# Shorter ELU for the layer-1 heads, and the first layer-2 weight split moved to the Pool engine

A Trainium2 kernel in raw Bass, reviewed for correctness before it was run.

## The reference

~~~python
import numpy as np
import jax
import jax.numpy as jnp
def _softmax(x, axis=-1):
    return jax.nn.softmax(x, axis=axis)
def _gelu(x):
    return jax.nn.gelu(x, approximate=True)
def _silu(x):
    return jax.nn.silu(x)
def _sigmoid(x):
    return jax.nn.sigmoid(x)
def _layernorm(x, axis=-1, eps=1e-05):
    m = jnp.mean(x, axis=axis, keepdims=True)
    v = jnp.var(x, axis=axis, keepdims=True)
    return (x - m) / jnp.sqrt(v + eps)
def _scatter_add(tgt, idx, src, axis=0):
    return tgt.at[idx].add(src)
def _segment_sum(src, seg, n):
    return jax.ops.segment_sum(src, seg, n)
kernel_name = 'mk_gps_d1_gnn_r8_5b1157'
def setup_inputs(seed: int=0):
    np.random.seed(seed)
    _w = jnp.asarray
    def _rec_inputs():
        import jax
        import jax.numpy as jnp
        _gk = jax.random.key(seed)
        x = -0.0002221 + 1 * jax.random.normal(jax.random.fold_in(_gk, 1), (1250, 768), jnp.float32)
        src = jax.random.randint(jax.random.fold_in(_gk, 2), (40000,), 0, 1250, jnp.int32)
        dst = jax.random.randint(jax.random.fold_in(_gk, 3), (40000,), 0, 1250, jnp.int32)
        _o = jnp.argsort(dst, stable=True)
        src = src[_o]
        dst = dst[_o]
        edge_type_3 = jax.random.randint(jax.random.fold_in(_gk, 12), (40000,), 0, 3, jnp.int32)
        return (x, src, dst, edge_type_3)
    x, src, dst, edge_type_3 = _rec_inputs()
    def _L0_gnn_setup():
        import jax, jax.numpy as jnp
        import numpy as np
        NEG_SLOPE = 0.2
        EPS = 1e-16
        N_NODES = 4096
        N_EDGES = 20000
        DIM = 768
        HEADS1 = 4
        OUT1 = DIM // HEADS1
        HEADS2 = 1
        OUT2 = DIM
        N_REL = 3
        def rgat_conv(x, W, q, k, b, src, dst, etype, heads, out_ch, n_nodes):
            xr = jnp.einsum('nd,rdf->rnf', x, W)
            oi = xr[etype, dst]
            oj = xr[etype, src]
            qi = oi @ q
            kj = oj @ k
            alpha = jax.nn.leaky_relu(qi + kj, NEG_SLOPE)
            m = jax.ops.segment_max(alpha, dst, num_segments=n_nodes)
            e = jnp.exp(alpha - m[dst])
            z = jax.ops.segment_sum(e, dst, num_segments=n_nodes)
            a = e / (z[dst] + EPS)
            msg = (a[:, :, None] * oj.reshape(-1, heads, out_ch)).reshape(-1, heads * out_ch)
            out = jax.ops.segment_sum(msg, dst, num_segments=n_nodes)
            return out + b
        key = jax.random.key(seed)
        ks = jax.random.split(key, 12)
        s = 0.02
        return {'x': jax.random.normal(ks[0], (N_NODES, DIM), dtype=jnp.float32), 'edge_index': jax.random.randint(ks[1], (2, N_EDGES), 0, N_NODES, dtype=jnp.int64), 'edge_type': jax.random.randint(ks[2], (N_EDGES,), 0, N_REL, dtype=jnp.int64), 'W1': jax.random.normal(ks[3], (N_REL, DIM, HEADS1 * OUT1), dtype=jnp.float32) * s, 'q1': jax.random.normal(ks[4], (HEADS1 * OUT1, HEADS1), dtype=jnp.float32) * s, 'k1': jax.random.normal(ks[5], (HEADS1 * OUT1, HEADS1), dtype=jnp.float32) * s, 'b1': jnp.zeros((HEADS1 * OUT1,), dtype=jnp.float32), 'W2': jax.random.normal(ks[6], (N_REL, DIM, HEADS2 * OUT2), dtype=jnp.float32) * s, 'q2': jax.random.normal(ks[7], (HEADS2 * OUT2, HEADS2), dtype=jnp.float32) * s, 'k2': jax.random.normal(ks[8], (HEADS2 * OUT2, HEADS2), dtype=jnp.float32) * s, 'b2': jnp.zeros((HEADS2 * OUT2,), dtype=jnp.float32)}
    _L0_gnn_all = _L0_gnn_setup()
    _L0_gnn_in = {k: v for k, v in _L0_gnn_all.items() if k in ('W1', 'q1', 'k1', 'b1', 'W2', 'q2', 'k2', 'b2')}
    del _L0_gnn_all
    def _L0_mix_setup():
        import jax, jax.numpy as jnp
        import numpy as np
        H = 12
        D = 64
        EPS = 1e-06
        def _phi(x):
            return jnp.where(x > 0, x + 1.0, jnp.exp(x))
        key = jax.random.key(seed)
        k1, k2, k3 = jax.random.split(key, 3)
        B, N, C = (4, 1024, 768)
        x = jax.random.normal(k1, (B, N, C), dtype=jnp.float32)
        W_qkv = jax.random.normal(k2, (C, 3 * C), dtype=jnp.float32) * C ** (-0.5)
        b_qkv = jnp.zeros((3 * C,), dtype=jnp.float32)
        W_out = jax.random.normal(k3, (C, C), dtype=jnp.float32) * C ** (-0.5)
        b_out = jnp.zeros((C,), dtype=jnp.float32)
        return {'x': x, 'W_qkv': W_qkv, 'b_qkv': b_qkv, 'W_out': W_out, 'b_out': b_out}
    _L0_mix_all = _L0_mix_setup()
    _L0_mix_in = {k: v for k, v in _L0_mix_all.items() if k in ('W_qkv', 'b_qkv', 'W_out', 'b_out')}
    del _L0_mix_all
    def _L0_ffn_setup():
        import jax, jax.numpy as jnp
        import numpy as np
        ACT_SCALE = 0.02
        W_SCALE = 0.01
        EFF_SCALE = ACT_SCALE * W_SCALE
        B, S, D, M = (8, 512, 768, 768)
        key = jax.random.key(seed)
        kx, kw, kb = jax.random.split(key, 3)
        x = jax.random.normal(kx, (B, S, D), dtype=jnp.float32)
        weight_t = jax.random.randint(kw, (D, M), -128, 128, dtype=jnp.int32).astype(jnp.int8)
        bias = jax.random.normal(kb, (M,), dtype=jnp.float32)
        return {'x': x, 'weight_t': weight_t, 'bias': bias}
    _L0_ffn_all = _L0_ffn_setup()
    _L0_ffn_in = {k: v for k, v in _L0_ffn_all.items() if k in ('weight_t', 'bias')}
    del _L0_ffn_all
    return {'x': x, 'src': src, 'dst': dst, 'edge_type_3': edge_type_3, 'L0_gnn_W1': _L0_gnn_in['W1'], 'L0_gnn_q1': _L0_gnn_in['q1'], 'L0_gnn_k1': _L0_gnn_in['k1'], 'L0_gnn_b1': _L0_gnn_in['b1'], 'L0_gnn_W2': _L0_gnn_in['W2'], 'L0_gnn_q2': _L0_gnn_in['q2'], 'L0_gnn_k2': _L0_gnn_in['k2'], 'L0_gnn_b2': _L0_gnn_in['b2'], 'L0_mix_W_qkv': _L0_mix_in['W_qkv'], 'L0_mix_b_qkv': _L0_mix_in['b_qkv'], 'L0_mix_W_out': _L0_mix_in['W_out'], 'L0_mix_b_out': _L0_mix_in['b_out'], 'L0_ffn_weight_t': _L0_ffn_in['weight_t'], 'L0_ffn_bias': _L0_ffn_in['bias']}
def reference(x, src, dst, edge_type_3, L0_gnn_W1, L0_gnn_q1, L0_gnn_k1, L0_gnn_b1, L0_gnn_W2, L0_gnn_q2, L0_gnn_k2, L0_gnn_b2, L0_mix_W_qkv, L0_mix_b_qkv, L0_mix_W_out, L0_mix_b_out, L0_ffn_weight_t, L0_ffn_bias):
    import jax
    import jax.numpy as jnp
    def _L0_gnn_ref(x, edge_index, edge_type, W1, q1, k1, b1, W2, q2, k2, b2):
        import jax, jax.numpy as jnp
        import numpy as np
        NEG_SLOPE = 0.2
        EPS = 1e-16
        N_NODES = 4096
        N_EDGES = 20000
        DIM = 768
        HEADS1 = 4
        OUT1 = DIM // HEADS1
        HEADS2 = 1
        OUT2 = DIM
        N_REL = 3
        def rgat_conv(x, W, q, k, b, src, dst, etype, heads, out_ch, n_nodes):
            xr = jnp.einsum('nd,rdf->rnf', x, W)
            oi = xr[etype, dst]
            oj = xr[etype, src]
            qi = oi @ q
            kj = oj @ k
            alpha = jax.nn.leaky_relu(qi + kj, NEG_SLOPE)
            m = jax.ops.segment_max(alpha, dst, num_segments=n_nodes)
            e = jnp.exp(alpha - m[dst])
            z = jax.ops.segment_sum(e, dst, num_segments=n_nodes)
            a = e / (z[dst] + EPS)
            msg = (a[:, :, None] * oj.reshape(-1, heads, out_ch)).reshape(-1, heads * out_ch)
            out = jax.ops.segment_sum(msg, dst, num_segments=n_nodes)
            return out + b
        src, dst = (edge_index[0], edge_index[1])
        n = x.shape[0]
        h = rgat_conv(x, W1, q1, k1, b1, src, dst, edge_type, HEADS1, OUT1, n)
        h = jax.nn.elu(h)
        out = rgat_conv(h, W2, q2, k2, b2, src, dst, edge_type, HEADS2, OUT2, n)
        return out
    def _L0_mix_ref(x, W_qkv, b_qkv, W_out, b_out):
        import jax, jax.numpy as jnp
        import numpy as np
        H = 12
        D = 64
        EPS = 1e-06
        def _phi(x):
            return jnp.where(x > 0, x + 1.0, jnp.exp(x))
        B, N, C = x.shape
        qkv = x @ W_qkv + b_qkv
        qkv = qkv.reshape(B, N, 3, H, D).transpose(2, 0, 3, 1, 4)
        q, k, v = (qkv[0], qkv[1], qkv[2])
        qf = _phi(q)
        kf = _phi(k)
        kv = jnp.einsum('bhnd,bhne->bhde', kf.astype(jnp.float32), v.astype(jnp.float32)).astype(v.dtype)
        y_num = jnp.einsum('bhnd,bhde->bhne', qf, kv)
        z = kf.astype(jnp.float32).sum(axis=2)
        y_den = jnp.einsum('bhnd,bhd->bhn', qf, z.astype(qf.dtype))
        y_den = jnp.maximum(y_den[..., None], EPS)
        y = (y_num / y_den).transpose(0, 2, 1, 3).reshape(B, N, C)
        return y @ W_out + b_out
    def _L0_ffn_ref(x, weight_t, bias):
        import jax, jax.numpy as jnp
        import numpy as np
        ACT_SCALE = 0.02
        W_SCALE = 0.01
        EFF_SCALE = ACT_SCALE * W_SCALE
        B, S, D, M = (8, 512, 768, 768)
        orig_shape = x.shape
        x_flat = x.reshape(-1, orig_shape[-1])
        x_int8 = jnp.clip(jnp.round(x_flat / ACT_SCALE), -128, 127).astype(jnp.int8)
        acc_i32 = jnp.matmul(x_int8, weight_t, preferred_element_type=jnp.int32)
        out = acc_i32.astype(jnp.float32) * jnp.float32(EFF_SCALE) + bias
        return out.reshape(orig_shape[:-1] + (M,))
    edge_index = jnp.stack([src, dst])
    xn = _layernorm(x, axis=-1)
    x = x + _L0_gnn_ref(xn, edge_index, edge_type_3, L0_gnn_W1, L0_gnn_q1, L0_gnn_k1, L0_gnn_b1, L0_gnn_W2, L0_gnn_q2, L0_gnn_k2, L0_gnn_b2) + _L0_mix_ref(xn[None], L0_mix_W_qkv, L0_mix_b_qkv, L0_mix_W_out, L0_mix_b_out)[0]
    x = x + _L0_ffn_ref(_layernorm(x, axis=-1)[None], L0_ffn_weight_t, L0_ffn_bias)[0]
    return x
_drawn_inputs = setup_inputs
def setup_inputs(seed=0):
    import zlib
    import numpy as np
    out = dict(_drawn_inputs(seed))
    spreads = {'L0_gnn_b1': (0.0, 0.1),
     'L0_gnn_b2': (0.0, 0.1),
     'L0_mix_b_qkv': (0.0, 0.1),
     'L0_mix_b_out': (0.0, 0.1)}
    factors = {'L0_gnn_W1': 4.827, 'L0_gnn_q1': 8.0, 'L0_gnn_k1': 8.0, 'L0_gnn_q2': 8.0, 'L0_gnn_k2': 8.0}
    for name, (base, spread) in spreads.items():
        noise = np.random.default_rng([zlib.crc32(name.encode()), seed]).standard_normal(out[name].shape)
        drawn = base * np.exp(spread * noise) if base else spread * noise
        out[name] = jnp.asarray(drawn.astype(out[name].dtype))
    for name, factor in factors.items():
        out[name] = (out[name] * factor).astype(out[name].dtype)
    return out
~~~

## The kernel before

This version passed the check below.

Parts that the change does not touch are left out, as marked.

~~~python
from contextlib import ExitStack
import concourse.bass as bass
from concourse import mybir
F32 = mybir.dt.float32
F16 = mybir.dt.float16
BF16 = mybir.dt.bfloat16
I32 = mybir.dt.int32
I8 = mybir.dt.int8
U16 = mybir.dt.uint16
ALU = mybir.AluOpType
ACT = mybir.ActivationFunctionType
AX = mybir.AxisListType
ds = bass.ds
P = 128
N = 1250
D = 768
E = 40000
R = 3
H = 4
HD = D // H
K6 = D // P
NB = -(-N // P)
NPAD = NB * P
TAIL = N - (NB - 1) * P
WD = 42
WK = WD * R
NW = -(-N // WD)
ND = NW * WD
DB = 3 * WD
NDB = ND // DB
DTAIL = N - (NDB - 1) * DB
ET = 125
NT = E // ET
CW = 384
XH = HD + 1
# ... lines 36 to 38 left out
EARLY = 5
PARTS = ((4, NDB), (0, 4))
BLOCKS = [b for b0, b1 in PARTS for b in range(b0, b1)]
NRG = 4
ROWS = ((0, 4), (4, 8), (8, NB))
RG = NPAD // NRG
BIG = -1e30
GW = 2 * DB
WN = 14
NWN = ND // WN
KN = WN * R
QN = NB * KN
NTAB = 96
GN = GW // WN
NG = ND // GW
M2_0 = 1
KEEP = 9984
WT_TILES = 2 * R * K6
PW = 25
PRE = 6
PM = 3 * K6
S0 = PRE * PM
SW = 2 * PM
S1 = S0 + SW * NW
LO_AT = (3, 8, 13, 18, 23, 28)
CT_EARLY = 7
TT = 5
TG = 2 * TT
UNITS = ((0, 4), (4, 7), (7, 10))
RR = 4
NTP = NT + 8
MAXG = 2 * -(-NT // TT) - 1
WU = WD // WN
NWP = NWN // 2
AW = P + 2
A_STEP = 4096
MAGIC = 12582912.0
SPLIT = 16.0
def build(nc, x, src, dst, et, W1, q1, k1, b1, W2, q2, k2, b2, Wqkv, bqkv, Wo, bo, wf, bf, W1t, W2t, out):
    ctx = ExitStack()
    with ctx:
        def sem(name):
            return ctx.enter_context(nc.semaphore(name))
# ... lines 82 to 133 left out
        X = place("X", [P, NB, D], F32, 67584)
        KF = place("KF", [P, NB, D], F32, 98304)
        V = place("V", [P, NB, K6, P + 1], F32, 129024)
        QF = place("QF", [P, K6, NPAD], F32, 98304)
# ... lines 138 to 177 left out
        CT = place("CT", [P, NWN, NB, R, WN], U16, 118464)
# ... lines 179 to 245 left out
        ps = ctx.enter_context(nc.psum_tensor("ps", [P, 8, 512], F32))
        ps16 = ps[:, :, :].bitcast(F16)
        psb = ps[:, :, :].bitcast(BF16).rearrange("p b n -> p (b n)")
        def scratch(name, shape, dt):
            return nc.dram_tensor(name, shape, dt, kind="Internal").ap()
# ... lines 251 to 402 left out
        CH = chunks()
        NE = 2 * NB + 2 * R * NB
# ... lines 405 to 413 left out
        W_K, W_V, W_S, W_Q = 0, NB, 3 * NB, 3 * NB + 3
        NHQ = 2 * K6
# ... lines 416 to 427 left out
        C_Q, C_O, C_X = 4, 6, 8
# ... lines 429 to 736 left out
        def _(pool):
# ... lines 738 to 772 left out
            def rstd_part(j, n, mean_var, out, rows=P, factor=1.0):
                pool.wait_ge(mv_done, n + 1)
                if factor == 1.0:
                    pool.tensor_tensor(vare[0:rows, j, :], mean_var[0:rows, 1:2], cst[0:rows, 0:1], ALU.add).then_inc(vare_done, 1)
                else:
                    pool.tensor_scalar(vare[0:rows, j, :], mean_var[0:rows, 1:2], 1e-5, factor ** -2, ALU.add, ALU.mult).then_inc(vare_done, 1)
                pool.wait_ge(vare_done, n + 1)
                pool.tensor_tensor(out[0:rows, :], vare[0:rows, j, :], cst[0:rows, 1:2], ALU.pow).then_inc(rstd_done, 1)
            def bias_parts():
# ... lines 782 to 784 left out
                pool.wait_ge(ob_step, 1)
                pool.tensor_tensor(kres[:, :], kbias[:, :], ksplit[:, 0, :], ALU.subtract).then_inc(ob_step, 1)
                pool.wait_ge(ob_step, 2)
                pool.tensor_copy(ksplit[:, 1, :], kres[:, :]).then_inc(ob_step, 1)
                pool.wait_ge(ob_step, 3)
                pool.tensor_tensor(kbias[:, :], kres[:, :], ksplit[:, 1, :], ALU.subtract).then_inc(ob_step, 1)
                pool.wait_ge(ob_step, 4)
                pool.tensor_copy(ksplit[:, 2, :], kbias[:, :]).then_inc(ob_step, 1)
            bias_parts()
            for n in range(NB):
                j = n % 4
                pool.wait_ge(mv_done, n + 1)
                if n >= 4:
                    pool.wait_ge(ln_done, n - 3)
                pool.tensor_tensor(nmr[:, j, :], cst[:, 4:5], mv[:, j, 0:1], ALU.subtract).then_inc(nmr_done, 1)
                rstd_part(n % 2, n, mv[:, j, :], rstd[:, j, :])
                pool.wait_ge(rstd_done, n + 1)
# ... lines 802 to 829 left out
            pool.wait_ge(qk_ready, 68)
            pool.tensor_tensor(qk[:, :, 1, :].rearrange("p k (t h) -> p k t h", t=2), qkn[:, :, :, :], qk[:, :, 0, :].rearrange("p k (t h) -> p k t h", t=2), ALU.subtract).then_inc(qk_ready, 1)
            pool.tensor_tensor(qk2[:, :, 1, :], qkn2[:, :, :], qk2[:, :, 0, :], ALU.subtract).then_inc(qk_ready, 1)
            pool.wait_ge(bias_in, 64)
            pool.tensor_tensor(ocol[:, :], ocol[:, :], o2col[:, :], ALU.add).then_inc(ob_step, 1)
            pool.tensor_tensor(bq1[:, :], bq_col[:, :], ones[:, 0:K6], ALU.add)
            pool.tensor_tensor(nbq[:, :], cst[:, 4:4 + K6], bq_col[:, :], ALU.subtract).then_inc(bq_done, 1)
            pool.memset(one3[:, :], 1.0)
            pool.wait_ge(ob_step, 6)
            pool.tensor_copy(osplit[:, 0, :], ocol[:, :]).then_inc(ob_step, 1)
            pool.wait_ge(ob_step, 7)
            pool.tensor_tensor(o2col[:, :], ocol[:, :], osplit[:, 0, :], ALU.subtract).then_inc(ob_step, 1)
            pool.wait_ge(ob_step, 8)
            pool.tensor_copy(osplit[:, 1, :], o2col[:, :]).then_inc(ob_step, 1)
            pool.wait_ge(ob_step, 9)
            pool.tensor_tensor(ocol[:, :], o2col[:, :], osplit[:, 1, :], ALU.subtract).then_inc(ob_step, 1)
            pool.wait_ge(ob_step, 10)
            pool.tensor_copy(osplit[:, 2, :], ocol[:, :]).then_inc(ob_step, 1)
            pool.tensor_copy(bsplit[:, 0, :], bcol[:, :]).then_inc(bf_step, 1)
            pool.wait_ge(bf_step, 1)
            pool.tensor_tensor(bres[:, :], bcol[:, :], bsplit[:, 0, :], ALU.subtract).then_inc(bf_step, 1)
            pool.wait_ge(bf_step, 2)
            pool.tensor_copy(bsplit[:, 1, :], bres[:, :]).then_inc(bf_step, 1)
            pool.wait_ge(bf_step, 3)
            pool.tensor_tensor(bcol[:, :], bres[:, :], bsplit[:, 1, :], ALU.subtract).then_inc(bf_step, 1)
            pool.wait_ge(bf_step, 4)
            pool.tensor_copy(bsplit[:, 2, :], bcol[:, :]).then_inc(bf_step, 1)
            with pool.Fori(W_V + 8, NWP) as w:
                codes_of(w)
            pool.wait_ge(ct_ev, NWP + 1)
            pool.memset(sel[:, :, :, :, :], 0.0).then_inc(sel_done, 1)
            pool.wait_ge(sel_done, 1)
            for h in range(H):
                for u in range(WU):
                    last = pool.affine_select(out=sel[:, h, u, :, :], in_=sel[:, h, u, :, :], compare_op=ALU.not_equal, fill=1.0, base=-(R * H + h),
                                              pattern=[[-H, R], [0, WN]], channel_multiplier=1)
            last.then_inc(sel_done, 1)
            for j in range(4):
                pool.wait_ge(oa_out[j], 16 * (2 * NB // 4))
            for j in range(2):
                pool.wait_ge(mb_out[j], 16 * NW // 2)
            pool.wait_ge(mk_step, H * NW)
            pool.wait_ge(mt_tr, NW)
            pool.wait_ge(g_done, 11 * NB)
            for j in range(2):
                pool.memset(pf[j][:, ND:ND + 4], 0.0)
            pool.memset(xrh[0][:, :, :, HD:HD + 1].rearrange("p r b o -> p (r b) o"), 1.0).then_inc(one_done, 1)
            pool.wait_ge(g_done, 12 * NB)
            pool.memset(xrh[1][:, :, :, HD:HD + 1].rearrange("p r b o -> p (r b) o"), 1.0).then_inc(one_done, 1)
            pool.wait_ge(mm_done, H * R * NB + 2)
            pool.memset(xt_hi[:, :, ND:NPAD], 0.0)
            pool.memset(xt_lo[:, :, ND:NPAD], 0.0).then_inc(pad_done, 1)
            pool.wait_ge(tq_st, 32)
            pool.memset(x2[0][:, :, 2 * D:2 * D + 1], 1.0)
            for j in range(2):
                pool.memset(ph2[j][:, GW:GW + 4], 0.0)
                pool.memset(pl2[j][:, GW:GW + 4], 0.0).then_inc(one_done, 1)
            def p_low(g, r, ss):
                for j in range(2):
                    n = H * R * NB + (g * R + r) * NB + 2 * ss + j
                    pool.wait_ge(phi_done, n - U2 + 1)
                    pool.wait_ge(mm_done, n + 1)
                    pool.tensor_tensor(pl2[j][:, 0:GW], p2[j][:, :], ph2[j][:, 0:GW], ALU.subtract).then_inc(plo_done, 1)
            p_low(0, 0, 0)
            pool.wait_ge(g_done, 18 * NB)
            for r in range(1, R):
                pool.memset(x2[r][:, :, 2 * D:2 * D + 1], 1.0).then_inc(one_done, 1)
            for g in range(NG):
                for r in range(R):
                    if g < NG - 1 or r == 0:
                        with pool.Fori(1 if g == 0 and r == 0 else 0, NB // 2) as ss:
                            p_low(g, r, ss)
                    else:
                        for ss in range(NB // 2):
                            p_low(g, r, ss)
                            for b in stats_of(r, ss):
                                rstd_part(b % 2, NB + b, fmv[:, b, :], frstd[:, b, :], DB, 50.0)
# ... lines 907 to 909 left out
        def _(act):
            def w_hi_part(c):
                act.wait_ge(w_in[c % 2], 16 * loads_to(c))
                if c >= 2:
                    weights_free(act, c - 2)
                act.activation(w_hi[c % 2][:, :, :], wst[c % 2][:, :, :], ACT.Copy).then_inc(w_hi_done, 1)
            def normalise(p):
                for n in (2 * p, 2 * p + 1):
# ... lines 918 to 933 left out
            def keys(n, bank, j):
                act.activation(ev_m[j][:, :], ps[:, bank, 0:CW], ACT.Relu, scale=-1.0).then_inc(kv_m, 1)
                act.wait_ge(kv_m, n + 1)
                act.activation(ev_m[j][:, :], ev_m[j][:, :], ACT.Exp, scale=-1.0).then_inc(kv_e, 1)
# ... lines 938 to 993 left out
            def exponential(n):
                g, q = n % NRG, n // NRG
                act.wait_ge(q_done, n + 1)
                if n >= NRG:
                    act.wait_ge(q_out, n - NRG + 1)
                act.activation(q_m[g][:, :], ps[:, g, 0:RG], ACT.Relu, bias=nbq[:, q:q + 1], scale=-1.0).then_inc(q_mm, 1)
                act.wait_ge(q_mm, n + 1)
                act.activation(q_m[g][:, :], q_m[g][:, :], ACT.Exp, scale=-1.0).then_inc(q_ee, 1)
# ... lines 1002 to 1028 left out
            for g, (b0, b1) in enumerate(ROWS):
                act.wait_ge(kr_done, g + 1)
                act.activation(kq[:, b0 * P:b1 * P], ps[0:2 * R * H, g, 0:(b1 - b0) * P], ACT.Copy).then_inc(kr_out, 1)
            act.wait_ge(kc_free, 1)
            act.activation(kcol_leak[:, :, :], kcol[:, :, R * H:2 * R * H], ACT.Copy, scale=0.2).then_inc(kl_done, 1)
# ... lines 1034 to 1051 left out
            def mask(w):
# ... lines 1053 to 1059 left out
                act.activation(mt[w % 2][:, :, :].rearrange("p a (u k) -> p u a k", u=WU),
                               CT[:, WU * w:WU * w + WU, :, :, :].rearrange("p u a r d -> p u a (r d)"),
                               ACT.Relu, bias=cst[:, 3:4], scale=BIG).then_inc(mt_done, 1)
            def mask_out(w):
                o = 1024 * mask_bank(w)
# ... lines 1065 to 1068 left out
                act.activation(mb[w % 2][0:WK, :], psb[0:WK, o:o + ND], ACT.Copy).then_inc(mb_done, 1)
            mask(0)
            node_values(2)
            mask_out(0)
            mask(1)
            node_values(3)
            for w in range(NW):
                if w >= 1:
                    mask_out(w)
                    if w + 1 < NW:
                        mask(w + 1)
                for n in products_of(w):
                    xr_part(n)
            for n in range(S1 // PM, NE):
                xr_part(n)
                j = n - (NE - 6)
                if j == 0:
                    act.wait_ge(qb_in[0], 16)
                    act.wait_ge(w_lo_done, C_2)
                if 0 <= j < 2:
                    act.activation(tb[j][:, :], qbc[0][:, 1, :], ACT.Exp, bias=kcol_leak[:, j, 0:1]).then_inc(y_exp, 1)
                elif 2 <= j < 4:
                    act.activation(vb_f[j - 2][:, :], qbc[0][:, 0, :], ACT.Exp, bias=kcol[:, j - 2, R * H:R * H + 1]).then_inc(x_done, 1)
            def head_tail(h, step):
                b0, b1 = PARTS[step // 3]
                if step % 3 == 0:
                    act.wait_ge(hm_step, 2 * h + step // 3 + 1)
                    if h >= 1:
                        act.wait_ge(hf_done, 2 * h)
                    act.activation(he_e[0:DB, b0:b1, :], he_m[0:DB, b0:b1, :], ACT.Relu, scale=-1.0).then_inc(hx_step, 1)
                elif step % 3 == 1:
                    act.wait_ge(hx_step, 6 * h + step)
                    act.activation(he_e[0:DB, b0:b1, :], he_e[0:DB, b0:b1, :], ACT.Exp, scale=-1.0).then_inc(hx_step, 1)
                else:
                    act.activation(he[0:DB, b0:b1, 0:HD], he_m[0:DB, b0:b1, :], ACT.Relu).then_inc(hx_step, 1)
            def head_sums(h):
                if h >= 1:
                    act.wait_ge(hf_done, 2 * h)
                for q, (b0, b1) in enumerate(PARTS):
                    act.wait_ge(mm_done, (h + 1) * R * NB + (2 if h < H - 1 else q + 1))
                    bank = bank_of(h, b0)
                    act.activation(he[0:DB, b0:b1, :].rearrange("p (a b) n -> p a (b n)", b=2), ps[0:DB, bank:bank + (b1 - b0) // 2, 0:2 * (HD + 1)],
                                   ACT.Copy).then_inc(he_done, 1)
            def pair(i, ss, sums_of=None):
                a, n = i % R * H + i // R, i * NB + 2 * ss
                for j in range(2):
                    act.wait_ge(v_step, n + j + 1)
                    act.activation(tb[j][:, :], qbc[i % 2][:, 1, :], ACT.Exp, bias=sub(kcol_leak, 2 * ss + j)[:, a:a + 1]).then_inc(y_exp, 1)
                if sums_of is not None:
                    head_sums(sums_of)
                for j in range(2):
                    act.wait_ge(p_done, n + j + 1)
                    act.activation(vb[j][:, :], qbc[i % 2][:, 0, :], ACT.Exp, bias=sub(kcol, 2 * ss + j)[:, R * H + a:R * H + a + 1]).then_inc(x_done, 1)
            for h in range(H):
                for r in range(R):
                    i = h * R + r
                    act.wait_ge(qb_in[i % 2], 16 * (i // 2 + 1))
                    if h >= 1 and r == 0:
                        pair(i, 0)
                        pair(i, 1, h - 1)
                        with act.Fori(2, NB // 2) as ss:
                            pair(i, ss)
                    elif h >= 1:
                        for ss in range(NB // 2):
                            pair(i, ss)
                            if 2 <= 5 * (r - 1) + ss < 8:
                                head_tail(h - 1, 5 * (r - 1) + ss - 2)
                    else:
                        with act.Fori(1 if i == 0 else 0, NB // 2) as ss:
                            pair(i, ss)
            head_sums(H - 1)
            def ht_hi(hf, k0, k1):
                for k in range(k0, k1):
                    b, n = BLOCKS[k], hf * NDB + k
                    act.wait_ge(tr_done, 2 * NB + n + 1)
                    act.activation(xt_hi[:, 3 * hf:3 * hf + 3, b * DB:(b + 1) * DB],
                                   ps[:, n % 4, 0:3 * DB].rearrange("p (k n) -> p k n", k=3), ACT.Copy).then_inc(th_done, 1)
            ht_hi(0, 0, 4)
            for step in range(6):
                head_tail(H - 1, step)
            ht_hi(0, 4, NDB)
            ht_hi(1, 0, NDB)
            w_hi_part(C_2)
            for g, (b0, b1) in enumerate(ROWS):
                act.wait_ge(kr_done, len(ROWS) + g + 1)
                act.activation(kq2[:, b0 * P:b1 * P], ps[0:2 * R, g, 0:(b1 - b0) * P], ACT.Copy).then_inc(kr_out, 1)
            act.wait_ge(kc_free, 2)
            act.activation(kcol_leak[:, :, 0:R], kcol[:, :, R:2 * R], ACT.Copy, scale=0.2).then_inc(kl_done, 1)
            w_hi_part(C_2 + 1)
            def x2_hi(m, ii):
                for j in range(2):
                    n = (2 * R + m) * NB + 2 * ii + j
                    act.wait_ge(ev_out[j], 16 * ((2 * R + m) * NB // 2 + ii) + 16)
                    act.wait_ge(g_done, 6 * NB + n + 1)
                    act.activation(ev2[j][:, 1, :], ps[:, 6 + j, 0:CW], ACT.Copy).then_inc(xr_hi, 1)
            def exp_v(g, r, ss):
                n = U2 + (g * R + r) * NB + 2 * ss
                for j in range(2):
                    act.wait_ge(v_step, V2_0 + 2 * (n - U2 + j) + 2)
                    act.activation(v2[j][:, :], v2[j][:, :], ACT.Exp).then_inc(x_done, 1)
            def p_hi(g, r, ss):
                n = U2 + (g * R + r) * NB + 2 * ss
                for j in range(2):
                    act.wait_ge(p_done, n + j + 3)
                    act.wait_ge(mm_done, n + j + 1)
                    act.activation(ph2[j][:, 0:GW], p2[j][:, :], ACT.Copy).then_inc(phi_done, 1)
            for m in range(2 * R):
                c = C_2 + m + 1
                if 1 <= m < 2 * R - 1:
                    with act.Fori(0, 3) as ii:
                        x2_hi(m, ii)
                        act.wait_ge(w_in[c % 2], 16 * loads_to(c))
                        weights_free(act, c - 2)
                        act.activation(w_hi[c % 2][:, ds(2 * ii, 2), :], wst[c % 2][:, ds(2 * ii, 2), :], ACT.Copy).then_inc(w_hi_done, 1)
                    with act.Fori(3, NB // 2) as ii:
                        x2_hi(m, ii)
# ... lines 1185 to 1200 left out
            def quantised(b):
                act.wait_ge(f_step, 2 * b + 2)
                act.activation(fq[b][0:DB, :], fn[b % 2][0:DB, :], ACT.Relu, bias=cst[0:DB, 2:3]).then_inc(fq_done, 1)
            for g in range(NG):
                for r in range(R):
# ... lines 1206 to 1226 left out
        def _(dve):
# ... lines 1228 to 1232 left out
            def tables(k):
                if k == 0:
# ... lines 1235 to 1238 left out
                    dve.scalar_tensor_tensor(e_key[:, 0:2, :], e_flt[:, 0:2, 1, :], 3.0, e_flt[:, 0:2, 2, :], ALU.mult, ALU.add)
                    dve.scalar_tensor_tensor(e_key[0:rest, 2, :], e_flt[0:rest, 2, 1, :], 3.0, e_flt[0:rest, 2, 2, :], ALU.mult, ALU.add).then_inc(e_step, 1)
                    dve.wait_ge(e_step, 2)
                    for c, rows in enumerate((P, P, rest)):
# ... lines 1243 to 1413 left out
            def wt_low(t, k):
                dve.wait_ge(wt_hi_done, t + 1)
                dve.scalar_tensor_tensor(wt_lo[k][:, :], wt[k][:, :], SPLIT, wt_hi[k][:, :], ALU.mult, ALU.subtract).then_inc(wt_lo_done, 1)
            def query_out(n):
                g, q = n % NRG, n // NRG
                dve.wait_ge(q_ee, n + 1)
                dve.scalar_tensor_tensor(QF[:, q, g * RG:(g + 1) * RG], ps[:, g, 0:RG], bq1[:, q:q + 1], q_m[g][:, :],
                                         ALU.add, ALU.max).then_inc(q_out, 1)
            dve.wait_ge(bq_done, 1)
            for h in range(NHQ):
# ... lines 1424 to 1454 left out
            for i in range(NB):
                if i + 1 < NB:
                    normalised(i + 1)
                for hf in range(2):
                    dve.wait_ge(y_hi, 2 * i + hf + 1)
                    dve.tensor_tensor(yt_lo[:, 3 * hf:3 * hf + 3, i * P:(i + 1) * P], ps[:, 2 + hf, 0:3 * P].rearrange("p (k n) -> p k n", k=3),
                                      yt_hi[:, 3 * hf:3 * hf + 3, i * P:(i + 1) * P], ALU.subtract).then_inc(y_lo, 1)
                if i == 0:
                    dve.wait_ge(wqk_step, 2)
                    dve.scalar_tensor_tensor(wqk_f[:, :, :], ps[:, 4, 0:K6 * 4 * R * H].rearrange("p (k s n) -> p k s n", k=K6, s=2)[:, :, 0, :], SPLIT ** -2,
                                             wqk_s[:, :, :], ALU.mult, ALU.add).then_inc(wqk_step, 1)
                    dve.scalar_tensor_tensor(wqk2_f[:, :, :], ps[:, 5, 0:K6 * 4 * R].rearrange("p (k s n) -> p k s n", k=K6, s=2)[:, :, 0, :], SPLIT ** -2,
                                             wqk2_s[:, :, :], ALU.mult, ALU.add).then_inc(wqk_step, 1)
                if i == 1:
                    dve.wait_ge(wqk_step, 6)
                    dve.tensor_tensor(wqk_lo[:, :, :], wqk_f[:, :, :], wqk_hi[:, :, :], ALU.subtract).then_inc(wqk_step, 1)
                    dve.tensor_tensor(wqk2_lo[:, :, :], wqk2_f[:, :, :], wqk2_hi[:, :, :], ALU.subtract).then_inc(wqk_step, 1)
                if i == NB - 2:
                    w_lo_part(C_O)
            dve.wait_ge(kc_done, 1)
            dve.tensor_copy(kcol[:, :, :], ps[:, 4, 0:NB * 2 * R * H].rearrange("p (i n) -> p i n", i=NB)).then_inc(kc_free, 1)
            def o_out(n):
                dve.wait_ge(oa_in[n % 4], 16 * (n // 4 + 1))
                dve.wait_ge(g_done, 4 * NB + n + 1)
                dve.tensor_tensor(oa[n % 4][:, :], ps[:, 6 + n % 2, 0:CW], oa[n % 4][:, :], ALU.add).then_inc(g_free, 1)
            o_out(0)
            w_lo_part(C_O + 1)
            for n in range(1, PRE - 1):
                o_out(n)
            for w in range(NW):
# ... lines 1485 to 1487 left out
                for k, h in enumerate(range(H - 1, -1, -1)):
# ... lines 1489 to 1496 left out
                    dve.tensor_tensor_reduce(out=tt_junk[k][0:WK, :], in0=kbc[0:WK, h, :], in1=mb[w % 2][0:WK, :], scale=1.0, scalar=2 * BIG,
                                             op0=ALU.subtract, op1=ALU.max, accum_out=mkt[0:WK, h, w:w + 1]).then_inc(mk_step, 1)
                if w in LO_AT:
                    w_lo_part(C_X + LO_AT.index(w))
            def softmax_tables(t0, nh, tr_count, q_sem, q_count, mr, qr, al, al2, mx, mx2, tq):
# ... lines 1502 to 1506 left out
                for r in range(R):
                    dve.tensor_tensor(al[0:NW, r, :, :].rearrange("p h (u d) -> p h u d", u=WU),
                                      mr[0:NW, :, :].rearrange("p h (u r d) -> p h u r d", u=WU, r=R)[:, :, :, r, :],
                                      qv[:, r, :, :].rearrange("p h (u d) -> p h u d", u=WU), ALU.add).then_inc(t_step, 1)
                dve.wait_ge(t_step, t0 + 4)
                flat = al[0:NW, :, :, :].rearrange("p a b c -> p (a b c)")
                dve.scalar_tensor_tensor(al2[0:NW, :, :, :].rearrange("p a b c -> p (a b c)"), flat, 0.2, flat, ALU.mult, ALU.max).then_inc(t_step, 1)
                dve.wait_ge(t_step, t0 + 5)
                dve.tensor_tensor(mx[0:NW, :, :], al2[0:NW, 0, :, :], al2[0:NW, 1, :, :], ALU.max).then_inc(t_step, 1)
                dve.wait_ge(t_step, t0 + 6)
                dve.tensor_tensor(mx2[0:NW, :, :], mx[0:NW, :, :], al2[0:NW, 2, :, :], ALU.max).then_inc(t_step, 1)
                dve.wait_ge(t_step, t0 + 7)
                dve.scalar_tensor_tensor(mx[0:NW, :, :], mx2[0:NW, :, :], 1e-2 * BIG, mx2[0:NW, :, :], ALU.is_gt, ALU.mult).then_inc(t_step, 1)
                dve.wait_ge(t_step, t0 + 8)
                tv = tq[0:NW, :, :, :].rearrange("p s (r h) d -> p s r h d", r=R)
                for r in range(R):
                    dve.tensor_tensor(tv[:, 0, r, :, :], qv[:, r, :, :], mx[0:NW, :, :], ALU.subtract).then_inc(t_step, 1)
                    dve.scalar_tensor_tensor(tv[:, 1, r, :, :], qv[:, r, :, :], 0.2, mx[0:NW, :, :], ALU.mult, ALU.subtract).then_inc(t_step, 1)
            softmax_tables(0, H, 1, qr_in, 16, mr, qr, al, al2, mx, mx2, tq)
            dve.sem_inc(v_step, 2)
            dve.sem_inc(p_done, 2)
            dve.sem_inc(plo_done, 2)
            dve.sem_inc(mm_done, 2)
            def head_z(h, q):
                b0, b1 = PARTS[q]
                dve.wait_ge(he_done, 2 * h + q + 1)
                dve.tensor_scalar(he_z[0:DB, b0:b1, :], he[0:DB, b0:b1, HD:HD + 1], 1e-30, None, ALU.max).then_inc(hz_step, 1)
                dve.wait_ge(hz_step, 4 * h + 2 * q + 1)
                dve.reciprocal(he_z[0:DB, b0:b1, :], he_z[0:DB, b0:b1, :]).then_inc(hz_step, 1)
            def head_scaled(h, blocks):
                q = 0 if blocks[0] >= PARTS[0][0] else 1
                dve.wait_ge(hz_step, 4 * h + 2 * q + 2)
                if h >= 1:
                    dve.wait_ge(h_st, 32 * h)
                elif blocks[0] == BLOCKS[0]:
                    dve.wait_ge(b1_in, 16)
                for b in blocks:
                    last = dve.scalar_tensor_tensor(he_m[0:DB, b, :], he[0:DB, b, 0:HD], he_z[0:DB, b, :], b1_bc[0:DB, h * HD:(h + 1) * HD],
                                                    ALU.mult, ALU.add)
                if blocks[-1] == PARTS[q][1] - 1:
                    last.then_inc(hm_step, 1)
            def head_out(h, q, b0, b1):
                dve.wait_ge(hx_step, 6 * h + 3 * q + 3)
                to = he_m[0:DB, b0:b1, :] if h < H - 1 else hn[1][0:DB, b0:b1, HD:CW]
                last = dve.scalar_tensor_tensor(to, he_e[0:DB, b0:b1, :], -1.0, he[0:DB, b0:b1, 0:HD], ALU.add, ALU.add)
                if b1 == PARTS[q][1]:
                    last.then_inc(hf_done, 1)
            def head_piece(h, k):
                if k == 0:
                    head_z(h, 0)
                    head_z(h, 1)
                elif k < 6:
                    head_scaled(h, BLOCKS[2 * k - 2:2 * k])
                elif k in (8, 9):
                    head_out(h, 0, *((4, 7), (7, NDB))[k - 8])
                elif k in (11, 12):
                    head_out(h, 1, *((0, 2), (2, 4))[k - 11])
            def weights_pair(i, ss, vb=vb):
                n = i * NB + 2 * ss
                for j in range(2):
                    dve.wait_ge(y_exp, n + j + 1)
                    dve.wait_ge(x_done, n + j + 1)
                    dve.wait_ge(p_done, n + j + 1)
                    dve.scalar_tensor_tensor(vb[j][:, :], vb[j][:, :], 2.0, tb[j][:, :], ALU.min, ALU.max).then_inc(v_step, 1)
                for j in range(2):
                    dve.wait_ge(v_step, n + j + 3)
                    dve.wait_ge(mm_done, n + j + 1)
                    dve.scalar_tensor_tensor(pf[j][:, 0:ND].rearrange("p (w d) -> p w d", d=WN), vb[j][:, :].rearrange("p (w d) -> p w d", d=WN), 2.0,
                                             CT[:, :, ds(2 * ss + j, 1), r, :].rearrange("p w o d -> p w (o d)"),
# ... lines 1576 to 1582 left out
                            weights_pair(0, 0, vb_f)
                        with dve.Fori(1 if r == 0 else 0, NB // 2) as ss:
                            weights_pair(i, ss)
                    else:
                        for ss in range(NB // 2):
                            weights_pair(i, ss)
                            if 5 * r + ss >= 2:
                                head_piece(h - 1, 5 * r + ss - 2)
            for q in range(2):
                head_z(H - 1, q)
                for k in range(3 - q):
                    head_scaled(H - 1, BLOCKS[6 * q + 2 * k:6 * q + 2 * k + 2])
            def ht_lo(hf, k0, k1):
                for k in range(k0, k1):
                    b, n = BLOCKS[k], hf * NDB + k
                    dve.wait_ge(th_done, 2 * NB + n + 1)
                    dve.tensor_tensor(xt_lo[:, 3 * hf:3 * hf + 3, b * DB:(b + 1) * DB],
                                      ps[:, n % 4, 0:3 * DB].rearrange("p (k n) -> p k n", k=3),
                                      xt_hi[:, 3 * hf:3 * hf + 3, b * DB:(b + 1) * DB], ALU.subtract).then_inc(tl_done, 1)
            ht_lo(0, 0, 4)
            for q in range(2):
                head_out(H - 1, q, *PARTS[q])
            ht_lo(0, 4, NDB)
            ht_lo(1, 0, NDB)
            w_lo_part(C_2)
            dve.wait_ge(kc_done, 2)
            dve.tensor_copy(kcol[:, :, 0:2 * R], ps[:, 4, 0:NB * 2 * R].rearrange("p (i n) -> p i n", i=NB)).then_inc(kc_free, 1)
            dve.sem_inc(mk2_step, 4)
            def x2_lo(m, ii):
                for j in range(2):
                    dve.wait_ge(xr_hi, m * NB + 2 * ii + j + 1)
                    dve.tensor_tensor(ev2[j][:, 0, :], ps[:, 6 + j, 0:CW], ev2[j][:, 1, :], ALU.subtract).then_inc(g_free, 1)
            def maxima2(m, ii):
                for jw in range(2):
                    w = 2 * (NB // 2 * (m - M2_0) + ii) + jw
                    dve.wait_ge(mb_in[jw], 16 * (NB // 2 * (m - M2_0) + ii) + 16)
                    dve.wait_ge(mk2_step, 2 * w + 4)
                    dve.memset(tick[:, jw:jw + 1], 0.0)
                    dve.tensor_tensor_reduce(out=tt_junk2[jw][0:WK, :], in0=kbc2[0:WK, :], in1=mb2[jw][0:WK, :], scale=1.0, scalar=2 * BIG,
                                             op0=ALU.subtract, op1=ALU.max, accum_out=mk2[jw][0:WK, :]).then_inc(mk2_step, 1)
                    dve.wait_ge(mk2_step, 2 * w + 5)
                    dve.tensor_copy(mkt[0:WK, 0, ds(w, 1)], mk2[jw][0:WK, :]).then_inc(mk2_step, 1)
            def low_piece(c, k):
                dve.wait_ge(w_hi_done, parts_to(c - 1) + k + 1)
                weights_free(dve, c - 2)
                dve.tensor_tensor(w_lo[c % 2][:, ds(2 * k, 2), :], wst[c % 2][:, ds(2 * k, 2), :], w_hi[c % 2][:, ds(2 * k, 2), :],
                                  ALU.subtract).then_inc(w_lo_done, 1)
            def p_v(g, r, ss):
                n = U2 + (g * R + r) * NB + 2 * ss
                for j in range(2):
                    s = 2 * ss + j
                    dve.wait_ge(p_done, n + j + 1)
                    dve.tensor_scalar(v2[j][:, :], qb2[g % 2][:, 1, r, :], sub(kcol_leak, s)[:, r:r + 1], None, ALU.add).then_inc(v_step, 1)
                    dve.wait_ge(v_step, V2_0 + 2 * (n - U2 + j) + 1)
                    dve.scalar_tensor_tensor(v2[j][:, :], qb2[g % 2][:, 0, r, :], sub(kcol, s)[:, R + r:R + r + 1], v2[j][:, :],
                                             ALU.add, ALU.max).then_inc(v_step, 1)
            def p_count(g, r, ss):
                n = U2 + (g * R + r) * NB + 2 * ss
# ... lines 1641 to 1665 left out
            def group_out(g, blocks=(0, 1)):
                dve.wait_ge(mm_done, H * R * NB + (g + 1) * R * NB + 2)
                for b in blocks:
# ... lines 1669 to 1673 left out
                    y = ot[b] if g < NG - 1 else fx[:, NDB - 2 + b, :]
                    dve.tensor_scalar(oz[b][0:DB, 0:1], ps[0:DB, bank + 1, CW:CW + 1], 1e-30, None, ALU.max).then_inc(o_step, 1)
                    dve.wait_ge(o_step, k + 1)
                    dve.reciprocal(oz[b][0:DB, 1:2], oz[b][0:DB, 0:1]).then_inc(o_step, 1)
                    dve.wait_ge(o_step, k + 2)
                    for hf in range(2):
                        dve.scalar_tensor_tensor(y[0:DB, hf * CW:(hf + 1) * CW], ps[0:DB, bank + hf, 0:CW], oz[b][0:DB, 1:2],
                                                 ac[b][0:DB, hf * CW:(hf + 1) * CW], ALU.mult, ALU.add).then_inc(o_step, 1)
            def weights_part(g, r, ss):
                p_v(g, r, ss)
                p_count(g, r, ss)
            def quantise(b):
                j = b % 2
                dve.wait_ge(rstd_done, NB + b + 1)
                if b >= 2:
                    dve.wait_ge(fq_done, b - 1)
                dve.tensor_scalar(fn[j][0:DB, :], fx[0:DB, b, :], fmv[0:DB, b, 0:1], frstd[0:DB, b, :], ALU.subtract, ALU.mult).then_inc(f_step, 1)
                dve.wait_ge(f_step, 2 * b + 1)
                dve.tensor_scalar(fn[j][0:DB, :], fn[j][0:DB, :], MAGIC, MAGIC + 127.0, ALU.add, ALU.min).then_inc(f_step, 1)
            for g in range(NG):
                dve.wait_ge(q2b_in[g % 2], 16 * (g // 2 + 1))
# ... lines 1695 to 1718 left out
            def block_out(b):
                dve.wait_ge(f_mm, b + 1)
                for hf in range(2):
                    cols = slice(hf * CW, (hf + 1) * CW)
                    dve.scalar_tensor_tensor(fx[0:DB, b, cols], ps[0:DB, 4 + 2 * (b % 2) + hf, 0:CW], 0.02 * 0.01, fx[0:DB, b, cols],
                                             ALU.mult, ALU.add).then_inc(f_out, 1)
            for b in range(NDB):
                block_out(b)
# ... lines 1727 to 2113 left out
_INS = ["x", "src", "dst", "edge_type_3", "L0_gnn_W1", "L0_gnn_q1", "L0_gnn_k1", "L0_gnn_b1", "L0_gnn_W2", "L0_gnn_q2",
        "L0_gnn_k2", "L0_gnn_b2", "L0_mix_W_qkv", "L0_mix_b_qkv", "L0_mix_W_out", "L0_mix_b_out", "L0_ffn_weight_t",
        "L0_ffn_bias"]
def kernel(**inputs):
# ... lines 2118 to 2123 left out
    for name in _INS:
# ... lines 2125 to 2129 left out
        args.append(nc.dram_tensor(f"in_{name}", a.shape, _mybir.dt.from_np(a.dtype), kind="ExternalInput").ap())
    for name in ("W1", "W2"):
        a = _np.ascontiguousarray(arrays[f"in_L0_gnn_{name}"].transpose(0, 2, 1))
        arrays[f"in_{name}t"] = a
        args.append(nc.dram_tensor(f"in_{name}t", a.shape, F32, kind="ExternalInput").ap())
    out = nc.dram_tensor("out_x", (N, D), F32, kind="ExternalOutput").ap()
# ... lines 2136 to 2139 left out
~~~

## The change

The layer-1 ELU becomes max(exp(min(x,0)) - 1, x), which reads `he_m` directly. ScalarE drops its positive-part Relu pass and does four steps per head instead of six. The high/low split of weight chunk `C_2` moves from ScalarE and VectorE to the Pool engine, where it runs beside the last head's tail and the transposes. ScalarE and VectorE can then go straight from the layer-2 transposes to the key products.

~~~diff
--- before.py
+++ after.py
@@ -878,8 +878,15 @@
             pool.memset(xrh[1][:, :, :, HD:HD + 1].rearrange("p r b o -> p (r b) o"), 1.0).then_inc(one_done, 1)
             pool.wait_ge(mm_done, H * R * NB + 2)
             pool.memset(xt_hi[:, :, ND:NPAD], 0.0)
             pool.memset(xt_lo[:, :, ND:NPAD], 0.0).then_inc(pad_done, 1)
+            pool.wait_ge(w_in[C_2 % 2], 16 * loads_to(C_2))
+            weights_free(pool, C_2 - 2)
+            pool.wait_ge(hf_done, 2 * H - 1)
+            pool.tensor_copy(w_hi[C_2 % 2][:, :, :], wst[C_2 % 2][:, :, :]).then_inc(w_hi_done, 1)
+            pool.wait_ge(hf_done, 2 * H)
+            pool.wait_ge(w_hi_done, C_2 + 1)
+            pool.tensor_tensor(w_lo[C_2 % 2][:, :, :], wst[C_2 % 2][:, :, :], w_hi[C_2 % 2][:, :, :], ALU.subtract).then_inc(w_lo_done, 1)
             pool.wait_ge(tq_st, 32)
             pool.memset(x2[0][:, :, 2 * D:2 * D + 1], 1.0)
             for j in range(2):
                 pool.memset(ph2[j][:, GW:GW + 4], 0.0)
@@ -1089,19 +1096,17 @@
                     act.activation(tb[j][:, :], qbc[0][:, 1, :], ACT.Exp, bias=kcol_leak[:, j, 0:1]).then_inc(y_exp, 1)
                 elif 2 <= j < 4:
                     act.activation(vb_f[j - 2][:, :], qbc[0][:, 0, :], ACT.Exp, bias=kcol[:, j - 2, R * H:R * H + 1]).then_inc(x_done, 1)
             def head_tail(h, step):
-                b0, b1 = PARTS[step // 3]
-                if step % 3 == 0:
-                    act.wait_ge(hm_step, 2 * h + step // 3 + 1)
+                b0, b1 = PARTS[step // 2]
+                if step % 2 == 0:
+                    act.wait_ge(hm_step, 2 * h + step // 2 + 1)
                     if h >= 1:
                         act.wait_ge(hf_done, 2 * h)
                     act.activation(he_e[0:DB, b0:b1, :], he_m[0:DB, b0:b1, :], ACT.Relu, scale=-1.0).then_inc(hx_step, 1)
-                elif step % 3 == 1:
-                    act.wait_ge(hx_step, 6 * h + step)
+                else:
+                    act.wait_ge(hx_step, 4 * h + step)
                     act.activation(he_e[0:DB, b0:b1, :], he_e[0:DB, b0:b1, :], ACT.Exp, scale=-1.0).then_inc(hx_step, 1)
-                else:
-                    act.activation(he[0:DB, b0:b1, 0:HD], he_m[0:DB, b0:b1, :], ACT.Relu).then_inc(hx_step, 1)
             def head_sums(h):
                 if h >= 1:
                     act.wait_ge(hf_done, 2 * h)
                 for q, (b0, b1) in enumerate(PARTS):
@@ -1130,10 +1135,10 @@
                             pair(i, ss)
                     elif h >= 1:
                         for ss in range(NB // 2):
                             pair(i, ss)
-                            if 2 <= 5 * (r - 1) + ss < 8:
-                                head_tail(h - 1, 5 * (r - 1) + ss - 2)
+                            if 3 <= 5 * (r - 1) + ss < 7:
+                                head_tail(h - 1, 5 * (r - 1) + ss - 3)
                     else:
                         with act.Fori(1 if i == 0 else 0, NB // 2) as ss:
                             pair(i, ss)
             head_sums(H - 1)
@@ -1143,13 +1148,12 @@
                     act.wait_ge(tr_done, 2 * NB + n + 1)
                     act.activation(xt_hi[:, 3 * hf:3 * hf + 3, b * DB:(b + 1) * DB],
                                    ps[:, n % 4, 0:3 * DB].rearrange("p (k n) -> p k n", k=3), ACT.Copy).then_inc(th_done, 1)
             ht_hi(0, 0, 4)
-            for step in range(6):
+            for step in range(4):
                 head_tail(H - 1, step)
             ht_hi(0, 4, NDB)
             ht_hi(1, 0, NDB)
-            w_hi_part(C_2)
             for g, (b0, b1) in enumerate(ROWS):
                 act.wait_ge(kr_done, len(ROWS) + g + 1)
                 act.activation(kq2[:, b0 * P:b1 * P], ps[0:2 * R, g, 0:(b1 - b0) * P], ACT.Copy).then_inc(kr_out, 1)
             act.wait_ge(kc_free, 2)
@@ -1545,11 +1549,11 @@
                                                     ALU.mult, ALU.add)
                 if blocks[-1] == PARTS[q][1] - 1:
                     last.then_inc(hm_step, 1)
             def head_out(h, q, b0, b1):
-                dve.wait_ge(hx_step, 6 * h + 3 * q + 3)
+                dve.wait_ge(hx_step, 4 * h + 2 * q + 2)
                 to = he_m[0:DB, b0:b1, :] if h < H - 1 else hn[1][0:DB, b0:b1, HD:CW]
-                last = dve.scalar_tensor_tensor(to, he_e[0:DB, b0:b1, :], -1.0, he[0:DB, b0:b1, 0:HD], ALU.add, ALU.add)
+                last = dve.scalar_tensor_tensor(to, he_e[0:DB, b0:b1, :], -1.0, he_m[0:DB, b0:b1, :], ALU.add, ALU.max)
                 if b1 == PARTS[q][1]:
                     last.then_inc(hf_done, 1)
             def head_piece(h, k):
                 if k == 0:
@@ -1603,9 +1607,8 @@
             for q in range(2):
                 head_out(H - 1, q, *PARTS[q])
             ht_lo(0, 4, NDB)
             ht_lo(1, 0, NDB)
-            w_lo_part(C_2)
             dve.wait_ge(kc_done, 2)
             dve.tensor_copy(kcol[:, :, 0:2 * R], ps[:, 4, 0:NB * 2 * R].rearrange("p (i n) -> p i n", i=NB)).then_inc(kc_free, 1)
             dve.sem_inc(mk2_step, 4)
             def x2_lo(m, ii):
~~~

## The check

The check is the build for the chip, then a run in the instruction-level simulator with its race detector on. The run must end, and the outputs must be finite and agree with the reference within bounds. The ways it can end:

A. it passes
B. a data race: two accesses to the same memory (SBUF, PSUM or DRAM) that nothing orders, a PSUM bank conflict among them
C. a semaphore race: a wait that different increments can meet, or an increment or clear that is not ordered with a wait and can change what the wait sees
D. deadlock or hang: instructions wait on each other for ever, whether the build finds the cycle, the simulator stops, or the run times out
E. NaN or inf turns up in an output or on the way
F. wrong values: finite, but they differ from the reference by more than the check allows
G. a read of memory that was never written or still holds another tile's data, or an access out of bounds
H. the build refuses the kernel: no space, an operand or instruction that the hardware rules do not allow, or a check of the builder such as low-precision accumulation
I. the chip stops the program with an error

## The review, before the run

**ELU numerics.** For x > 0, `he_e` is exp(0) = 1, so max(0, x) = x. For x ≤ 0, exp(x) - 1 ≥ x, so the max keeps exp(x) - 1. `ALU.add, ALU.max` with -1.0 computes exactly this. Safe.

**`hx_step` counts.** Each head now gives 4 increments.
- The Exp steps wait for 4h+1 and 4h+3, which are the Relu steps just before them.
- `head_out` waits for `4 * h + 2 * q + 2`: 4h+2 for part 0 and 4h+4 for part 1.
- `step // 2` picks the part and the `hm_step` target correctly, and the last head runs `range(4)`.

**Placement.** The test `3 <= 5 * (r - 1) + ss < 7` gives steps 0 and 1 at r=1, ss=3,4, and steps 2 and 3 at r=2, ss=0,1. In 5r+ss units these are 8, 9, 10 and 11.
- VectorE raises `hm_step` at 5 and 7.
- VectorE needs the Exp results at 10 and 13.
- No cycle arises.

**`he_m` and `he`.**
- `head_out` reads and writes `he_m` through the same access pattern.
- Both ScalarE steps on that part are finished by the `hx_step` wait.
- `head_scaled` of the next head still waits for `h_st`.
- `he` has one reader fewer, and `head_sums` still waits for `hf_done`. Safe.

**Pool arithmetic.** The copy casts to the dtype of `w_hi`, and the subtraction has the same form as `low_piece`. No PSUM operand is involved. The copy-to-subtract dependency has an explicit wait, which the Trainium skill (GPSIMD Engine Reference) asks for when one Pool instruction reads partitions that another core wrote.

**Buffers.** Addresses are placed by hand and most are not shown. Pool already waits for `mm_done`, `w_in`, `weights_free` and `hf_done` at 2H-1 and then 2H. That looks chosen to release the head buffers. An alias with `hn`, which PE still transposes at that time, would not be covered.

**Deadlock.** The earlier Pool outputs `one_done` and `pad_done` precede the new waits. The head tail does not appear to need a later Pool instruction.

**`w_hi_done` deserves the least trust.** It used to be a counter raised by ScalarE in chunk order. Now Pool raises it for `C_2` while ScalarE still raises it for `C_2 + 1`. The layout of the loops suggests `C_2` = 14 (`C_X` = 8 plus six layer-1 chunks). Pool then waits:

`pool.wait_ge(w_hi_done, C_2 + 1)`

That value is 15, and fourteen increments come from earlier chunks. The fifteenth is meant to be Pool's own copy. ScalarE's `w_hi_part(C_2 + 1)` waits only for `w_in` of the other buffer, for chunk `C_2 - 1` to be free, and, by program order, for `kr_done` and `kc_free`.

Those last two follow from the transposed activations and the key products. They imply `hf_done` = 2H, but not that Pool's copy is complete, because Pool merely starts that copy after 2H-1. The removed `w_hi_part(C_2)` gave this order by ScalarE program order, and nothing visible replaces it.

If Pool is late, ScalarE's increment makes 15 and Pool's wait passes before its own copy has finished. In typical timing Pool wins by several microseconds, so values would be right. The order is still unproved, and a detector working on orderings can object.

It would be closed if PE waited for `w_lo_done` of `C_2` before issuing the layer-2 key products. The PE block is not shown, but those products use `wqk2`, so such a wait is unlikely.

**`w_lo_done`** has the same shape: Pool raises it for `C_2`, VectorE for `C_2 + 1`. VectorE presumably waits for `w_hi_done` = 16, which covers Pool's copy but not Pool's subtraction. If VectorE's part sits after the first `x2_lo`, PE's use of `C_2` orders it. Otherwise PE's wait for chunk `C_2` may be ambiguous too.

Chances: A 35%, B 9%, C 47%, D 3%, E 1%, F 2%, G 1%, H 1%, I 1%.

Forecast: C

## The result

The version failed with a semaphore race.

~~~text
SemaphoreRace: Activation (I-4076) increments semaphore 118:w_hi_done from 15 to 16 and is not ordered after Pool (I-1918)'s wait for it >= 15, which can be met by Pool (I-1915) (incremented it to 15) and also by this update: on hardware the wait may pass after either.
~~~

## The repair

A later version passed the same check. Against the failing version:

~~~diff
--- before.py
+++ after.py
@@ -875,19 +875,18 @@
                 pool.memset(pf[j][:, ND:ND + 4], 0.0)
             pool.memset(xrh[0][:, :, :, HD:HD + 1].rearrange("p r b o -> p (r b) o"), 1.0).then_inc(one_done, 1)
             pool.wait_ge(g_done, 12 * NB)
             pool.memset(xrh[1][:, :, :, HD:HD + 1].rearrange("p r b o -> p (r b) o"), 1.0).then_inc(one_done, 1)
             pool.wait_ge(mm_done, H * R * NB + 2)
             pool.memset(xt_hi[:, :, ND:NPAD], 0.0)
             pool.memset(xt_lo[:, :, ND:NPAD], 0.0).then_inc(pad_done, 1)
             pool.wait_ge(w_in[C_2 % 2], 16 * loads_to(C_2))
             weights_free(pool, C_2 - 2)
-            pool.wait_ge(hf_done, 2 * H - 1)
             pool.tensor_copy(w_hi[C_2 % 2][:, :, :], wst[C_2 % 2][:, :, :]).then_inc(w_hi_done, 1)
             pool.wait_ge(hf_done, 2 * H)
             pool.wait_ge(w_hi_done, C_2 + 1)
             pool.tensor_tensor(w_lo[C_2 % 2][:, :, :], wst[C_2 % 2][:, :, :], w_hi[C_2 % 2][:, :, :], ALU.subtract).then_inc(w_lo_done, 1)
             pool.wait_ge(tq_st, 32)
             pool.memset(x2[0][:, :, 2 * D:2 * D + 1], 1.0)
             for j in range(2):
                 pool.memset(ph2[j][:, GW:GW + 4], 0.0)
                 pool.memset(pl2[j][:, GW:GW + 4], 0.0).then_inc(one_done, 1)
@@ -1152,18 +1151,19 @@
             for step in range(4):
                 head_tail(H - 1, step)
             ht_hi(0, 4, NDB)
             ht_hi(1, 0, NDB)
             for g, (b0, b1) in enumerate(ROWS):
                 act.wait_ge(kr_done, len(ROWS) + g + 1)
                 act.activation(kq2[:, b0 * P:b1 * P], ps[0:2 * R, g, 0:(b1 - b0) * P], ACT.Copy).then_inc(kr_out, 1)
             act.wait_ge(kc_free, 2)
             act.activation(kcol_leak[:, :, 0:R], kcol[:, :, R:2 * R], ACT.Copy, scale=0.2).then_inc(kl_done, 1)
+            act.wait_ge(w_lo_done, C_2 + 1)
             w_hi_part(C_2 + 1)
             def x2_hi(m, ii):
                 for j in range(2):
                     n = (2 * R + m) * NB + 2 * ii + j
                     act.wait_ge(ev_out[j], 16 * ((2 * R + m) * NB // 2 + ii) + 16)
                     act.wait_ge(g_done, 6 * NB + n + 1)
                     act.activation(ev2[j][:, 1, :], ps[:, 6 + j, 0:CW], ACT.Copy).then_inc(xr_hi, 1)
             def exp_v(g, r, ss):
                 n = U2 + (g * R + r) * NB + 2 * ss
~~~

## Which parts matter

Each of these was run through the same check:

- only the part of the repair at lines 884 to 884 (from `pool.wait_ge(hf_done, 2 * H - 1)`) of the failing version: failed with a semaphore race, as before
- only the part of the repair at lines 1161 to 1161 (from `w_hi_part(C_2 + 1)`) of the failing version: passed the check

## Why

**The fault.** `w_hi_done` is a counter of finished high halves of the weight chunks (some chunks after `C_2 + 1` raise it in pieces). Before the change, both raises concerned here came from ScalarE. `w_hi_part(C_2)` stood before `w_hi_part(C_2 + 1)`, so program order on one engine kept the numbers in step with the chunks.

The change gives the raise for `C_2` to Pool:

`pool.tensor_copy(w_hi[C_2 % 2][:, :, :], wst[C_2 % 2][:, :, :]).then_inc(w_hi_done, 1)`

ScalarE keeps the raise for the next chunk in `w_hi_part(C_2 + 1)`. Pool then waits:

`pool.wait_ge(w_hi_done, C_2 + 1)`

The tool's "wait for it >= 15" makes `C_2` 14. Fourteen raises come from earlier chunks. The fifteenth should be Pool's copy, and the sixteenth should be ScalarE's.

In the simulated run the order was the intended one: Pool (I-1915) took the counter to 15, and ScalarE (I-4076) took it to 16. Nothing forces that order.

- In the lines printed, ScalarE reaches its raise through the transposed activations, `kr_done` and `kc_free`, and inside `w_hi_part` through `w_in` and `weights_free(act, c - 2)`.
- None of those printed waits is on a Pool instruction that follows Pool's wait.
- If ScalarE came first, its raise would make 14 into 15 and Pool's wait would pass before Pool's own copy had reported.

That is the message: the wait can be met by Pool's raise "and also by this update".

**The repair.** The effective line is the new ScalarE wait ahead of the raise:

`act.wait_ge(w_lo_done, C_2 + 1)`

The `w_lo_done` raise for `C_2` is on Pool's `tensor_tensor`, which stands after Pool's wait on `w_hi_done`. ScalarE therefore cannot raise for `C_2 + 1` until Pool has passed that wait and finished the subtraction. The wait for 15 can then be met only by Pool's copy.

The new wait must not itself be met by VectorE's low half of chunk `C_2 + 1`. The body of `w_lo_part` is left out, but the similar `low_piece` waits on `w_hi_done` before it subtracts. If `w_lo_part` does likewise, VectorE's raise needs ScalarE's, which now needs Pool's. The passing run agrees.

This cures the fault rather than silencing the check, because it adds a real ordering edge. ScalarE pays by waiting for Pool.

**The other line.** Deleting `pool.wait_ge(hf_done, 2 * H - 1)` alone failed as before. It lets the copy start earlier but orders neither raise against the wait. The part at `w_hi_part(C_2 + 1)` alone passed, so the deletion has nothing to do with the fault. The shorter ELU needed no repair.

**Not settled.** The runs do not show whether ScalarE could really overtake Pool in time. They also do not show whether waits on `w_lo_done` were ambiguous in the failing version, since the run stopped at `w_hi_done`. A separate semaphore for Pool's copy should also work for Pool's own wait, but any other waiter that counts `C_2` in `w_hi_done` would have to change too (not run).

## On a chip

The ambiguity is real on a chip, since nothing printed stops ScalarE's raise from satisfying Pool's wait, but no run shows the overtaking, and the code puts several ScalarE steps in front of that raise. Even then the subtraction might come out right: by the GPSIMD Engine Reference of the Trainium skill each core works on its own 16 partitions and starts its next instruction when it finishes its share, and both Pool instructions take the same partitions. Whether another waiter on the counter would be harmed is not shown.

## The review in hindsight

The forecast was right. The deciding step was to see that one counter now had raises from two engines, to count them (14 earlier, Pool's meant as the fifteenth, ScalarE's as the sixteenth), and to ask what holds ScalarE's back: "The removed `w_hi_part(C_2)` gave this order by ScalarE program order, and nothing visible replaces it." The tool names the same semaphore, the same wait value and the same two engines.

One step was loose. The review justified the copy-to-subtract wait by the rule about partitions that another core wrote. Both instructions cover the same full partition range, so that case does not arise, and the rule says nothing about the harm if this wait passes early.

The suspicion about `w_lo_done` was neither confirmed nor refuted. The failing run stopped at `w_hi_done`, and the repair also delays the ScalarE raise that VectorE's next low half presumably follows.

## What to carry to other kernels

When work moves from one engine to another, list every semaphore it raises and check whether the old engine still raises the same one. A counter whose values stand for successive items can lean on program order while only one engine's compute instructions raise it (DMA completions have no such order); split over two engines, check for each wait what orders a later raise after that wait, or after the raises the wait is meant to count. Such an edge can come from making the later raiser wait for a signal that the waiter gives after its wait, as the passing run did with `w_lo_done`. Letting the earlier work start sooner did not supply it here.
